# A change to a kernel

A Trainium2 kernel in raw Bass. Each change is traced through the code before it is run; then its result is given, and at the end why.

## The inputs

From the reference program:

~~~python
kernel_name = 'mk_conv_preact_d1_conv_nchw512_f99206'
_drawn_inputs = setup_inputs
def setup_inputs(seed: int = 0):
    np.random.seed(seed)
    _w = jnp.asarray
    def _rec_inputs():
        import jax
        import jax.numpy as jnp
        _gk = jax.random.key(seed)
        x = -8.268e-05 + 0.9999 * jax.random.normal(jax.random.fold_in(_gk, 1), (32, 512, 56, 56), jnp.float32)
        return x
    x = _rec_inputs()
    def _L0_conv_setup():
        import jax, jax.numpy as jnp
        import numpy as np
        N, C, H, W = (32, 512, 56, 56)
        M = 4
        CM = C // M
        K1 = 5
        K2 = 3
        P2 = 512 // 2
        def _dw_conv(f, kern, dil, pad):
            n, cm, h, w = f.shape
            fr = f.reshape(1, n * cm, h, w)
            kr = kern.reshape(n * cm, 1, kern.shape[-2], kern.shape[-1])
            o = jax.lax.conv_general_dilated(fr, kr, window_strides=(1, 1), padding=[(pad, pad), (pad, pad)], rhs_dilation=(dil, dil), feature_group_count=n * cm, dimension_numbers=('NCHW', 'OIHW', 'NCHW'))
            return o.reshape(n, cm, h, w)
        key = jax.random.key(seed)
        ks = jax.random.split(key, 13)
        s = lambda i, shape: jax.random.normal(ks[i], shape, jnp.float32) * 0.05
        return dict(x=jax.random.normal(ks[0], (N, C, H, W), jnp.float32), W_conv=s(1, (CM, C)), b_conv=s(2, (CM,)), wk=s(3, (K1 * K1,)), bk=s(4, (K1 * K1,)), wck=s(5, ()), bck=s(6, ()), wk2=s(7, (K2 * K2,)), bk2=s(8, (K2 * K2,)), wck2=s(9, ()), bck2=s(10, ()), W_fuse=s(11, (P2, CM)), b_fuse=s(12, (P2,)))
    _L0_conv_all = _L0_conv_setup()
    _L0_conv_in = {k: v for k, v in _L0_conv_all.items() if k in ('W_conv', 'b_conv', 'wk', 'bk', 'wck', 'bck', 'wk2', 'bk2', 'wck2', 'bck2', 'W_fuse', 'b_fuse', )}
    del _L0_conv_all
    return {
        "x": x,
        "L0_conv_W_conv": _L0_conv_in["W_conv"],
        "L0_conv_b_conv": _L0_conv_in["b_conv"],
        "L0_conv_wk": _L0_conv_in["wk"],
        "L0_conv_bk": _L0_conv_in["bk"],
        "L0_conv_wck": _L0_conv_in["wck"],
        "L0_conv_bck": _L0_conv_in["bck"],
        "L0_conv_wk2": _L0_conv_in["wk2"],
        "L0_conv_bk2": _L0_conv_in["bk2"],
        "L0_conv_wck2": _L0_conv_in["wck2"],
        "L0_conv_bck2": _L0_conv_in["bck2"],
        "L0_conv_W_fuse": _L0_conv_in["W_fuse"],
        "L0_conv_b_fuse": _L0_conv_in["b_fuse"],
    }
def setup_inputs(seed=0):
    import zlib
    import numpy as np
    out = dict(_drawn_inputs(seed))
    spreads = {}
    factors = {'L0_conv_b_conv': 3.98,
     'L0_conv_wk': 64.0,
     'L0_conv_bk': 39.633,
     'L0_conv_wk2': 200.0,
     'L0_conv_bk2': 200.0}
    for name, (base, spread) in spreads.items():
        noise = np.random.default_rng([zlib.crc32(name.encode()), seed]).standard_normal(out[name].shape)
        drawn = base * np.exp(spread * noise) if base else spread * noise
        out[name] = jnp.asarray(drawn.astype(out[name].dtype))
    for name, factor in factors.items():
        out[name] = (out[name] * factor).astype(out[name].dtype)
    return out
~~~

## The kernel

This version passes the check below. Parts that the changes do not touch are left out, as marked.

~~~python
from contextlib import ExitStack
import concourse.bass as bass
from concourse import mybir
ALU = mybir.AluOpType
ACT = mybir.ActivationFunctionType
AX = mybir.AxisListType
F32 = mybir.dt.float32
F32R = mybir.dt.float32r
F16 = mybir.dt.float16
U32 = mybir.dt.uint32
P = 128
N, C, H, W = 32, 512, 56, 56
CM = 128
CT = C // P
CPG = 16
EPS = 1e-5
K1, K2 = 5, 3
HALO = 2
HW = H * W
GROUP_ROWS = 8
GROUPS = H // GROUP_ROWS
CHUNK = GROUP_ROWS * W
BAND_ROWS = GROUP_ROWS // 2
BAND = BAND_ROWS * W
TILE_ROWS, TILE_COLS = 8, 8
TILE = TILE_ROWS * TILE_COLS
TILES = W // TILE_COLS
WIN_ROWS = TILE_ROWS + 2 * HALO
WIN_COLS = TILE_COLS + 2 * HALO
WIN = WIN_ROWS * WIN_COLS
RING = 2 * GROUPS
AHEAD = RING - 1
CHUNKS = N * GROUPS
CONV_LEAD = 2
ROUND_LEAD = 3
STATS_LEAD = 10
Y_START = 2
BN = 6
VAR_AT = 2 * CT
STEPS_AT = 3 * CT
NORM_STEPS = 6
NORM_FROM = 4
EVEN, ODD = range(2)
SEAM = HALO * W
TOP = 2.0 ** 14
XN_MAX = (CPG * HW) ** 0.5
XN_MEAN_MAX = CPG ** 0.5
TINY = 2.0 ** -60
def window(q):
    left, right = TILE_COLS * q - HALO, TILE_COLS * (q + 1) + HALO
    lo, hi = max(left, 0), min(right, W)
    return lo, hi, lo - left, hi - left
def share(band_row, top, bottom):
    lo = max(-HALO, band_row, top)
    hi = min(-HALO + WIN_ROWS, band_row + BAND_ROWS, bottom)
    return lo - band_row, lo + HALO, hi - lo
def build(nc, x, w_conv, b_conv, wk, bk, wck, bck, wk2, bk2, wck2, bck2, w_fuse, b_fuse, out):
    x_chunks = x.rearrange("n (t p) h w -> n p t (h w)", p=P)
    out_chunks = out.rearrange("n (t p) h w -> n p t (h w)", p=P)
    with ExitStack() as ctx:
        def sb(name, shape, dt=F32):
            return ctx.enter_context(nc.sbuf_tensor(name, shape, dt))
        def banks(name, count=1):
            return ctx.enter_context(nc.psum_tensor(name, [P, 512 * count], F32))
        def sem(name):
            return ctx.enter_context(nc.semaphore(name))
        x_ring = sb("x_ring", [P, CT, RING * CHUNK])
        x_hi = sb("x_hi", [P, 3, CT, CHUNK + 2], F32R)
        x_lo = sb("x_lo", [P, 3, CT, CHUNK + 2], F32R)
        f_pair = sb("f_pair", [P, TILES, 2, TILE])
        fp = sb("fp", [P, 2, TILES * 2 * TILE], F16)
        ft = sb("ft", [P, 3, 2, TILES * CM], F16)
        o_hi = sb("o_hi", [P, 2, 2, BAND], F32R)
        o_lo = sb("o_lo", [P, 2, 2, BAND], F32R)
# ... lines 75 to 81 left out
        KC = 2 * T1 + 2 * T2 + 4
        tap_half = sb("tap_half", [P, T1 + T2])
        tap_rows = [sb("tap_rows1", [P, K1, K1]), sb("tap_rows2", [P, K2, K2])]
        lines = [sb("lines1", [P, K1, WIN_COLS]), sb("lines2", [P, K2, WIN_COLS])]
        band_term = sb("band_term", [P, K1, WIN_COLS])
        wconv_raw = sb("wconv_raw", [P, C])
        wfuse_raw = sb("wfuse_raw", [P, 2, CM])
        wconv_t = sb("wconv_t", [P, CT, CM])
        wn_hi = sb("wn_hi", [P, CT, CM], F32R)
# ... lines 91 to 110 left out
        bconv_scaled = sb("bconv_scaled", [P, 1])
        shift_pair = sb("shift_pair", [P, CT, 2])
        wn = sb("wn", [P, CT, CM])
        wsq = sb("wsq", [P, C])
        wnorm2 = sb("wnorm2", [P, C // CPG])
        wnorm = sb("wnorm", [P, C // CPG])
        wreach = sb("wreach", [P, 1])
# ... lines 118 to 131 left out
        def band_view(b):
            return b[:, 0:2 * BAND].rearrange("p (k r w) -> p k r w", k=2, w=W)
        odd_v, even_v = band_view(odd_bank), band_view(even_bank)
        def band_columns(b):
            return b[:, 0:2 * BAND].rearrange("p (k n) -> p k n", k=2)
        y_halves = y_banks[:, :].rearrange("p (h k n) -> p h k n", h=2, k=2)
        f_all = f_pair[:, :, :, :].rearrange("p q a m -> p (q a m)")
        first_loaded = [sem(f"first_loaded{k}") for k in range(GROUPS)]
        x_loaded = sem("x_loaded")
        y_stored = sem("y_stored")
        params_loaded = sem("params_loaded")
        seam_zeroed = sem("seam_zeroed")
        masks_zeroed = sem("masks_zeroed")
# ... lines 145 to 178 left out
        gf_ready = sem("gf_ready")
        fh_ready = sem("fh_ready")
        fl_ready = sem("fl_ready")
        t_done = sem("t_done")
        windows_read = sem("windows_read")
        sp_paced = sem("sp_paced")
        dve_paced = sem("dve_paced")
# ... lines 186 to 192 left out
        def slot(n):
            return (n % 2) * HW
        def small_slot(j):
            j = j % GROUPS
            return 2 if j == GROUPS - 1 else j % 2
        def group_no(n, j):
            return GROUPS * n + j
        def even_split(g):
            return 2 * g + 1
        def odd_split(g):
            return 2 * g + 2
        def y_no(g, h):
            return 2 * g + h + 1
        def loaded(n, j):
            return 16 * (group_no(n, j) - GROUPS + 1)
        def ahead(j, lead, here, there):
            k = j + lead
            base = there if GROUPS <= k < 2 * GROUPS else here
            return base + (k % GROUPS) * CHUNK
        @block.sync
        def _(sp):
            def load(n, j, signal):
                at = (GROUPS * n + j) * CHUNK
                sp.dma_start(x_ring[:, :, at:at + CHUNK],
                             x_chunks[n, :, :, j * CHUNK:(j + 1) * CHUNK]).then_inc(signal, 16)
            load(0, 0, first_loaded[0])
            sp.dma_start(wconv_raw[:, :], w_conv).then_inc(params_loaded, 16)
            sp.dma_start(wfuse_raw[:, :, :], w_fuse.rearrange("(h p) c -> p h c", p=P)).then_inc(params_loaded, 16)
            sp.dma_start(bconv[:, :], b_conv.rearrange("(p a) -> p a", a=1)).then_inc(params_loaded, 16)
            for h in range(2):
                sp.dma_start(bfuse[:, h:h + 1], b_fuse[h * P:(h + 1) * P].rearrange("(p a) -> p a", a=1))\
                    .then_inc(params_loaded, 16)
            at = 0
            for v, size in ((wk, T1), (bk, T1), (wk2, T2), (bk2, T2), (wck, 1), (bck, 1), (wck2, 1), (bck2, 1)):
                sp.dma_start(taps_row[:, at:at + size], v.rearrange("(a n) -> a n", a=1)).then_inc(params_loaded, 16)
                at += size
            for k in range(1, GROUPS):
                load(0, k, first_loaded[k])
            for k in range(GROUPS, AHEAD):
                load(1, k - GROUPS, x_loaded)
                sp.wait_ge(x_loaded, loaded(1, k - GROUPS))
            START = 16 * (AHEAD - GROUPS)
            sp.sem_inc(y_stored, START)
            def transpose(g, j, first=False):
                sl = small_slot(j)
                sp.wait_ge(fl_ready, g + 1)
                sp.sem_inc(sp_paced, 1)
                if not first:
                    sp.wait_ge(windows_read, g - 1)
                    sp.sem_inc(sp_paced, 1)
                sp.dma_start_transpose(ft[:, sl, :, :].rearrange("p a (q c) -> p (a q) c", c=CM),
                                       fp[:, :, :].rearrange("p a m -> p (a m)")).then_inc(t_done, 16)
            def store(k, loads=True, earlier=True):
                sp.wait_ge(y_added, Y_START + y_no(k + 1, 1))
                sp.sem_inc(sp_paced, 1)
                if earlier:
                    sp.wait_ge(y_stored, 16 * k + START)
                    sp.sem_inc(sp_paced, 1)
                    sp.wait_ge(x_loaded, 16 * k + START if loads else START + 16 * (CHUNKS - AHEAD))
                    sp.sem_inc(sp_paced, 1)
                sp.dma_start(out_chunks[k // GROUPS, :, :, bass.ds(k % GROUPS * CHUNK, CHUNK)],
                             x_ring[:, :, bass.ds((k % RING) * CHUNK, CHUNK)]).then_inc(y_stored, 16)
            def load_ahead(k):
                m = k + AHEAD
                sp.dma_start(x_ring[:, :, bass.ds((m % RING) * CHUNK, CHUNK)],
                             x_chunks[m // GROUPS, :, :, bass.ds(m % GROUPS * CHUNK, CHUNK)]).then_inc(x_loaded, 16)
            def step(n, j, plain):
                g = group_no(n, j)
                if plain or g + CONV_LEAD < CHUNKS:
                    transpose(g + CONV_LEAD, j + CONV_LEAD)
                if plain or g > 0:
                    loads = plain or g - 1 < CHUNKS - AHEAD
                    store(g - 1, loads, plain or g > 1)
                    if loads:
                        load_ahead(g - 1)
            def image(n, plain):
                for j in range(GROUPS):
                    step(n, j, plain)
# ... lines 271 to 274 left out
                image(n, True)
            image(N - 2, False)
            image(N - 1, False)
            store(CHUNKS - 1, loads=False)
            sp.wait_ge(y_stored, START + 16 * CHUNKS)
        @block.gpsimd
        def _(pool):
            pool.memset(ident[:, :], 0.0).then_inc(masks_zeroed, 1)
            pool.memset(place[:, :, :], 0.0).then_inc(masks_zeroed, 1)
            pool.memset(group_avg[:, :], 1.0 / CPG).then_inc(masks_zeroed, 1)
            pool.memset(x_ring[:, :, 2 * HW - SEAM:2 * HW], 0.0).then_inc(seam_zeroed, 1)
            pool.memset(ones[:, :], 1.0).then_inc(masks_ready, 1)
            pool.memset(band_f32[:, :, :], 0.0).then_inc(bands_zeroed, 1)
# ... lines 288 to 297 left out
            pool.affine_select(out=ga, in_=ga, compare_op=ALU.is_ge, fill=0.0, base=0,
                               pattern=[[-CPG, P // CPG], [0, CPG]], channel_multiplier=1).then_inc(masks_zeroed, 1)
            pool.wait_ge(masks_zeroed, 4)
            pool.affine_select(out=ga, in_=ga, compare_op=ALU.is_ge, fill=0.0, base=CPG - 1,
                               pattern=[[CPG, P // CPG], [0, CPG]], channel_multiplier=-1).then_inc(masks_ready, 1)
            def split_x(g, j, at, tiles=range(CT)):
                s = small_slot(j)
                for t in tiles:
                    pool.wait_ge(xh_ready, CT * g + t + 1)
                    pool.tensor_tensor(x_lo[:, s, t, 0:CHUNK], x_ring[:, t, bass.ds(at, CHUNK)],
                                       x_hi[:, s, t, 0:CHUNK].bitcast(F32), ALU.subtract).then_inc(xl_ready, 1)
            def rest_of_f(g):
                pool.wait_ge(fh_ready, g + 1)
                if not isinstance(g, int) or g > 0:
                    pool.wait_ge(t_done, 16 * g)
                pool.tensor_tensor(fp[:, 1, :], f_all, fp[:, 0, :], ALU.subtract).then_inc(fl_ready, 1)
            def split_shift(n):
                s = small_slot(0)
                pair_hi, pair_lo = x_hi[:, s, :, CHUNK:CHUNK + 2], x_lo[:, s, :, CHUNK:CHUNK + 2]
                pool.wait_ge(dev_ready, n + 1)
                pool.sem_inc(paced, 1)
                pool.tensor_scalar(shift_pair[:, :, 0], grp[:, :, 0], -1.0, None, ALU.mult)
                pool.tensor_copy(shift_pair[:, :, 1], dev[:, :]).then_inc(pair_step, 1)
                pool.wait_ge(pair_step, 2 * n + 1)
                pool.sem_inc(paced, 1)
                pool.tensor_copy(pair_hi, shift_pair[:, :, :]).then_inc(pair_step, 1)
                pool.wait_ge(pair_step, 2 * n + 2)
                pool.tensor_tensor(pair_lo, shift_pair[:, :, :], pair_hi.bitcast(F32),
                                   ALU.subtract).then_inc(pair_ready, 1)
            def rest_of_weights(n):
                pool.wait_ge(wnh_ready, n + 1)
                pool.tensor_tensor(wn_lo[:, :, :], wn[:, :, :], wn_hi[:, :, :].bitcast(F32),
                                   ALU.subtract).then_inc(wn_ready, 1)
            def image(n, final):
                here, there = pool.snap(slot(n)), pool.snap(slot(n + 1))
                for j in range(GROUPS):
                    g, k, at = group_no(n, j + ROUND_LEAD), j + ROUND_LEAD, ahead(j, ROUND_LEAD, here, there)
                    if final and k >= GROUPS:
                        pass
                    elif j == NORM_FROM:
                        split_shift(n + 1)
                        split_x(g, k, at)
                        rest_of_weights(n + 1)
                    else:
                        split_x(g, k, at)
                    if not final or j + CONV_LEAD < GROUPS:
                        rest_of_f(group_no(n, j + CONV_LEAD))
            split_x(0, 0, 0)
            steps = [0]
            def link(ins):
                steps[0] += 1
                ins.then_inc(bands_step, 1)
                pool.wait_ge(bands_step, steps[0])
# ... lines 351 to 371 left out
            split_x(1, 1, CHUNK)
            split_shift(0)
            rest_of_weights(0)
            rest_of_f(0)
            split_x(2, 2, 2 * CHUNK)
            rest_of_f(1)
            with pool.Fori(0, N - 1) as n:
                image(n, False)
            image(N - 1, True)
        @block.scalar
        def _(act):
            def root(n):
                act.wait_ge(var_ready, n + 1)
                nc.scalar.activation(std, var[:, :], ACT.Sqrt).then_inc(std_ready, 1)
            def square_deviations(n):
                act.wait_ge(dev_ready, n + 1)
                nc.scalar.activation(dev2[:, :], dev[:, :], ACT.Square).then_inc(dev2_ready, 1)
            def round_weights(n):
                act.wait_ge(wn_step, n + 1)
                nc.scalar.activation(wn_hi[:, :, :], wn[:, :, :], ACT.Copy).then_inc(wnh_ready, 1)
            def image_biases(g, n):
                act.wait_ge(f_done, g + 1)
                pair = f_bank[:, CHUNK:CHUNK + 2]
                nc.scalar.activation(bias_f[:, :], pair[:, 0:1], ACT.Identity,
                                     bias=bconv_scaled[:, 0:1], scale=f_scale[:, 0:1]).then_inc(gain_ready, 1)
                nc.scalar.activation(gain[:, :], pair[:, 1:2], ACT.Relu,
                                     bias=bconv[:, 0:1]).then_inc(gain_ready, 1)
                act.wait_ge(gain_ready, 2 * n + 2)
            def round_x(j, at, tiles):
                for t in tiles:
                    nc.scalar.activation(x_hi[:, small_slot(j), t, 0:CHUNK], x_ring[:, t, bass.ds(at, CHUNK)],
                                         ACT.Copy).then_inc(xh_ready, 1)
            def make_f(g):
                act.wait_ge(f_done, g + 1)
                if not isinstance(g, int) or g > 0:
                    act.wait_ge(fl_ready, g)
                by_rows = f_bank[:, 0:CHUNK].rearrange("p (r q c) -> p q r c", q=TILES, c=TILE_COLS)
                by_tiles = f_pair[:, :, 0, :].rearrange("p q (r c) -> p q r c", c=TILE_COLS)
                nc.scalar.activation(by_tiles, by_rows, ACT.Relu,
                                     bias=bias_f[:, 0:1], scale=f_scale[:, 0:1]).then_inc(f_ready, 1)
            def make_gf(g):
                act.wait_ge(f_ready, g + 1)
                nc.scalar.activation(f_pair[:, :, 1, :], f_pair[:, :, 0, :], ACT.Copy,
                                     scale=gain[:, 0:1]).then_inc(gf_ready, 1)
            def round_f(g):
                act.wait_ge(gf_ready, g + 1)
                if not isinstance(g, int) or g > 0:
                    act.wait_ge(t_done, 16 * g)
                nc.scalar.activation(fp[:, 0, :], f_all, ACT.Copy).then_inc(fh_ready, 1)
            def round_band(b, to):
                nc.scalar.activation(o_hi[:, :, to, :], band_columns(b), ACT.Copy,
                                     scale=o_scale[:, 0:1]).then_inc(oh_ready, 1)
            def step(n, j, here, there, final=False):
                g = group_no(n, j)
                lead, rounds = g + CONV_LEAD, not (final and j + ROUND_LEAD >= GROUPS)
                convs = not (final and j + CONV_LEAD >= GROUPS)
                at = ahead(j, ROUND_LEAD, here, there)
                act.wait_ge(even_done, g + 1)
                round_band(even_bank, EVEN)
                act.wait_ge(odd_done, g + 1)
                round_band(odd_bank, ODD)
                if j == NORM_FROM and not final:
                    square_deviations(n + 1)
                if rounds:
                    if j + ROUND_LEAD >= GROUPS:
                        act.wait_ge(x_loaded, loaded(n + 1, j + ROUND_LEAD - GROUPS))
                    round_x(j + ROUND_LEAD, at, (0, 1))
                    if j == NORM_FROM and not final:
                        root(n + 1)
                    round_x(j + ROUND_LEAD, at, (2, 3))
                if convs:
                    if j + CONV_LEAD == GROUPS:
                        image_biases(lead, n + 1)
                    make_f(lead)
                    make_gf(lead)
                    if j == NORM_FROM and not final:
                        round_weights(n + 1)
                    round_f(lead)
            def image(n, final):
                here, there = act.snap(slot(n)), act.snap(slot(n + 1))
                for j in range(GROUPS):
                    step(n, j, here, there, final)
            act.wait_ge(wnorm2_ready, 1)
            nc.scalar.activation(wnorm[:, :], wnorm2[:, :], ACT.Sqrt).then_inc(wnorm_ready, 1)
            act.wait_ge(first_loaded[0], 16)
            round_x(0, 0, range(CT))
            act.wait_ge(first_loaded[1], 16)
            round_x(1, CHUNK, range(CT))
            square_deviations(0)
            root(0)
            round_weights(0)
            image_biases(0, 0)
            make_f(0)
            make_gf(0)
            round_f(0)
            act.wait_ge(first_loaded[2], 16)
            round_x(2, 2 * CHUNK, range(CT))
            make_f(1)
            make_gf(1)
            round_f(1)
            with act.Fori(0, N - 1) as n:
                image(n, False)
            image(N - 1, True)
            act.wait_ge(even_done, CHUNKS + 1)
            act.wait_ge(y_done, y_no(CHUNKS - 1, 1))
            nc.scalar.activation(o_hi[:, :, EVEN, 0:SEAM], band_columns(even_bank)[:, :, 0:SEAM],
                                 ACT.Copy, scale=o_scale[:, 0:1]).then_inc(oh_ready, 1)
        @block.vector
        def _(dve):
            links = [0]
            def link(ins):
                links[0] += 1
                ins.then_inc(dve_chain, 1)
                dve.wait_ge(dve_chain, links[0])
            nc.vector.memset(pace[:, :], 0.0).then_inc(y_added, Y_START)
            nc.vector.memset(even_bank[:, :], 0.0).then_inc(seam_zeroed, 1)
            dve.wait_ge(place_ready, 2)
            nc.vector.tensor_reduce(row_place[:, :], place[:, :, :], AX.X, ALU.add).then_inc(places_ready, 1)
            nc.vector.tensor_reduce(col_place[:, :], place[:, :, :].rearrange("p r c -> p c r"),
                                    AX.X, ALU.add).then_inc(places_ready, 1)
            def channel_stats(at, k, tiles=range(CT)):
                for t in tiles:
                    ins = nc.vector.bn_stats(stats[:, t, bass.ds(BN * k, BN)], x_ring[:, t, bass.ds(at, CHUNK)])
                return ins
            dve.wait_ge(first_loaded[0], 16)
            channel_stats(0, 0)
            dve.wait_ge(setup_mm, 1)
            link(nc.vector.tensor_copy(taps[:, :], small_bank[:, 0:KC]))
            s = 2 * T1 + 2 * T2
# ... lines 501 to 504 left out
                                             taps[:, k + 1:k + 2], ALU.mult, ALU.add))
            nc.vector.tensor_copy(tap_half[0:TILE, :], tap_coef[0:TILE, 0, :])
            link(nc.vector.tensor_copy(tap_half[TILE:P, :], tap_coef[TILE:P, 1, :]))
            link(nc.vector.tensor_tensor(wsq[:, :], wconv_raw[:, :], wconv_raw[:, :], ALU.mult))
            nc.vector.tensor_reduce(wnorm2[:, :], wsq[:, :].rearrange("p (g e) -> p g e", e=CPG),
                                    AX.X, ALU.add).then_inc(wnorm2_ready, 1)
            link(nc.vector.tensor_scalar(babs[:, :], bconv[:, :], -1.0, None, ALU.mult))
            link(nc.vector.tensor_tensor(babs[:, :], babs[:, :], bconv[:, :], ALU.max))
            dve.wait_ge(wnorm_ready, 1)
            link(nc.vector.tensor_reduce(wreach[:, :], wnorm[:, :], AX.X, ALU.add))
            link(nc.vector.tensor_scalar(bound[:, 0:1], wreach[:, :], XN_MEAN_MAX, babs[:, 0:1], ALU.mult, ALU.add))
# ... lines 516 to 536 left out
            ins.then_inc(coef_ready, 1)
            dve.wait_ge(setup_mm, 2)
            nc.vector.tensor_copy(wconv_t[:, :, :],
                                  y_banks[:, 0:CT * CM].rearrange("p (t o) -> p t o", t=CT)).then_inc(wconv_ready, 1)
            dve.wait_ge(setup_mm, 3)
            link(nc.vector.tensor_copy(wfuse_t[:, :, :],
                                       y_banks[:, 512:512 + 2 * P].rearrange("p (h o) -> p h o", h=2)))
            link(nc.vector.tensor_copy(wfuse_hi[:, :, :], wfuse_t[:, :, :]))
            nc.vector.tensor_tensor(wfuse_lo[:, :, :], wfuse_t[:, :, :], wfuse_hi[:, :, :].bitcast(F32),
                                    ALU.subtract).then_inc(wfuse_ready, 1)
            def small(ins, n, k):
                ins.then_inc(norm_step, 1)
                dve.wait_ge(norm_step, NORM_STEPS * n + k)
            def norm_channels(n):
                dve.wait_ge(stats_done, n + 1)
                nc.vector.memset(pace[:, :], 0.0)
                for t in range(CT):
                    ins = nc.vector.bn_aggr(chan[:, t, :], stats[:, t, :])
                ins.then_inc(chan_ready, 1)
            def norm_deviations(n):
                dve.wait_ge(grp_done, 2 * n + 1)
                small(nc.vector.tensor_copy(grp[:, :, :], small_bank[:, 0:2 * CT].rearrange("p (t s) -> p t s", s=2)),
                      n, 1)
                nc.vector.tensor_tensor(dev[:, :], chan[:, :, 0], grp[:, :, 0], ALU.subtract).then_inc(dev_ready, 1)
            def norm_variance(n):
                dve.wait_ge(grp_done, 2 * n + 2)
                nc.vector.scalar_tensor_tensor(var[:, :], small_bank[:, VAR_AT:VAR_AT + CT], EPS, grp[:, :, 1],
                                               ALU.add, ALU.add).then_inc(var_ready, 1)
            def norm_weights(n):
                dve.wait_ge(std_ready, n + 1)
                nc.vector.reciprocal(rstd[:, :], std)
                small(nc.vector.reciprocal(rstd2, std), n, 2)
                small(nc.vector.tensor_tensor(newton, rstd[:, :], rstd2, ALU.mult), n, 3)
                small(nc.vector.tensor_tensor(newton, var[:, :], newton, ALU.mult), n, 4)
                small(nc.vector.tensor_scalar(newton, newton, -0.5, 1.5, ALU.mult, ALU.add), n, 5)
                small(nc.vector.tensor_tensor(rvec, rstd[:, :], newton, ALU.mult), n, 6)
                factors = rvec.rearrange("p (t a) -> p t a", a=1).broadcast_to([P, CT, CM])
                nc.vector.tensor_tensor(wn[:, :, :], wconv_t[:, :, :], factors, ALU.mult).then_inc(wn_step, 1)
            for j in range(1, GROUPS):
                dve.wait_ge(first_loaded[j], 16)
                ins = channel_stats(j * CHUNK, j)
            ins.then_inc(stats_done, 1)
            norm_channels(0)
            norm_deviations(0)
            norm_variance(0)
            norm_weights(0)
            dve.wait_ge(lines_ready, 1)
            dve.wait_ge(bands_zeroed, 1)
            rows1 = band_f32[:, 0, :].rearrange("p (r c) -> p r c", c=WIN_COLS)
            for row in range(TILE_ROWS):
                acc = rows1[:, row:row + K1, :]
                link(nc.vector.scalar_tensor_tensor(acc, lines[0][:, :, :], row_place[:, row:row + 1],
                                                    acc, ALU.mult, ALU.add))
            dve.wait_ge(bands2_ready, 1)
            link(nc.vector.tensor_copy(band_hi[:, :, :], band_f32[:, :, :]))
            nc.vector.tensor_tensor(band_lo[:, :, :], band_f32[:, :, :], band_hi[:, :, :],
                                    ALU.subtract).then_inc(bands_ready, 1)
            def rest_of_band(b, to, value):
                dve.wait_ge(oh_ready, value)
                nc.vector.scalar_tensor_tensor(o_lo[:, :, to, :], band_columns(b), o_scale[:, 0:1],
                                               o_hi[:, :, to, :].bitcast(F32),
                                               ALU.mult, ALU.subtract).then_inc(ol_ready, 1)
            def add_y(g, h, at, before=None):
                dve.wait_ge(y_done, y_no(g, h))
                parts = ([(before, 0, SEAM), (at, SEAM, CHUNK)] if before is not None else [(at, 0, CHUNK)])
                for start, lo, hi in parts:
                    xs = x_ring[:, h:h + 3:2, bass.ds(start, hi - lo)]
                    ins = nc.vector.scalar_tensor_tensor(xs, y_halves[:, h, :, lo:hi], bfuse[:, h:h + 1], xs,
                                                         ALU.add, ALU.add)
                ins.then_inc(y_added, 1)
            def step(n, j, here, there, stats_on, norms):
                g = group_no(n, j)
                at, before = ((here, there + HW - SEAM) if j == 0 else (here + j * CHUNK - SEAM, None))
                k = (j + STATS_LEAD) % GROUPS
                image_ahead = n + (j + STATS_LEAD) // GROUPS
                stats_at = (there if j + STATS_LEAD < 2 * GROUPS else here) + k * CHUNK
                if norms and j == NORM_FROM:
                    norm_deviations(n + 1)
                rest_of_band(even_bank, EVEN, even_split(g))
                rest_of_band(odd_bank, ODD, odd_split(g))
                if norms and j == NORM_FROM:
                    norm_variance(n + 1)
                if stats_on:
                    dve.wait_ge(x_loaded, loaded(image_ahead, k))
                    dve.sem_inc(dve_paced, 1)
                    channel_stats(stats_at, k, (0,))
                if norms and j == NORM_FROM:
                    norm_weights(n + 1)
                elif stats_on:
                    channel_stats(stats_at, k, (1, 2))
                add_y(g, 0, at, before)
                if stats_on:
                    ins = channel_stats(stats_at, k, (1, 2, 3) if norms and j == NORM_FROM else (3,))
                    if k == GROUPS - 1:
                        ins.then_inc(stats_done, 1)
                if norms and j == NORM_FROM - 1:
                    norm_channels(n + 1)
                add_y(g, 1, at, before)
            def image(n, later):
                here, there = dve.snap(slot(n)), dve.snap(slot(n + 1))
                for j in range(GROUPS):
                    stats_on = (j + STATS_LEAD) // GROUPS <= later
                    step(n, j, here, there, stats_on, later > 0)
            for k in range(STATS_LEAD - GROUPS):
                dve.wait_ge(x_loaded, loaded(1, k))
                channel_stats(HW + k * CHUNK, k)
            with dve.Fori(0, N - 2) as n:
                image(n, 2)
            image(N - 2, 1)
            image(N - 1, 0)
            last = slot(N - 1) + HW - SEAM
            dve.wait_ge(oh_ready, even_split(CHUNKS))
            nc.vector.scalar_tensor_tensor(o_lo[:, :, EVEN, 0:SEAM], band_columns(even_bank)[:, :, 0:SEAM],
                                           o_scale[:, 0:1], o_hi[:, :, EVEN, 0:SEAM].bitcast(F32),
                                           ALU.mult, ALU.subtract).then_inc(ol_ready, 1)
            for h in range(2):
                dve.wait_ge(y_done, y_no(CHUNKS, h))
                xs = x_ring[:, h:h + 3:2, last:last + SEAM]
                nc.vector.scalar_tensor_tensor(
# ... lines 656 to 658 left out
        def _(pe):
            def three(dst, w, m, start, stop):
                nc.tensor.matmul(dst, w[0], m[0], start=start, stop=False)
                nc.tensor.matmul(dst, w[0], m[1], start=False, stop=False)
                return nc.tensor.matmul(dst, w[1], m[0], start=False, stop=stop)
            pe.wait_ge(params_loaded, 16 * 13)
            pe.wait_ge(masks_ready, 3)
            nc.tensor.matmul(small_bank[:, 0:KC], ones[0:1, :], taps_row[:, :], start=True, stop=True)\
                .then_inc(setup_mm, 1)
# ... lines 668 to 674 left out
            def average_channels(n):
                pe.wait_ge(chan_ready, n + 1)
                nc.tensor.matmul(small_bank[:, 0:2 * CT], group_avg[:, :], chan[:, :, :],
                                 start=True, stop=True).then_inc(grp_done, 1)
            def average_deviations(n):
                pe.wait_ge(dev2_ready, n + 1)
                nc.tensor.matmul(small_bank[:, VAR_AT:VAR_AT + CT], group_avg[:, :], dev2[:, :],
                                 start=True, stop=True).then_inc(grp_done, 1)
            def conv_in(g, j, first_of=None, between=None):
# ... lines 684 to 697 left out
                ins.then_inc(f_done, 1)
            def bands(view, band_row, j, fresh=False):
                top = 0 if j == 0 else -HALO
                bottom = GROUP_ROWS if j == GROUPS - 1 else GROUP_ROWS + HALO
                to_row, win_row, rows = share(band_row, top, bottom)
                s = small_slot(j)
                for q in range(TILES):
                    lo, hi, c0, c1 = window(q)
                    dst = view[:, :, to_row:to_row + rows, lo:hi]
                    fh, fl = [ft[:, s, a, q * CM:(q + 1) * CM] for a in range(2)]
                    bh, bl = [v[:, :, :].rearrange("p k (r c) -> p k r c", c=WIN_COLS)
                                       [:, :, win_row:win_row + rows, c0:c1] for v in (band_hi, band_lo)]
                    nc.tensor.matmul(dst, fh, bh, start=fresh and q == 0, stop=False, skip_group_check=True)
                    nc.tensor.matmul(dst, fh, bl, start=False, stop=False, skip_group_check=True)
                    ins = nc.tensor.matmul(dst, fl, bh, start=False, stop=q == TILES - 1, skip_group_check=True)
                return ins
            def fuse(g, h):
                if h == 0:
                    pe.wait_ge(ol_ready, odd_split(g))
                pe.wait_ge(y_added, Y_START + y_no(g, h) - 2)
                for k in range(2):
                    m = [o[:, k, :, :].rearrange("p s n -> p (s n)") for o in (o_hi, o_lo)]
                    ins = three(y_halves[:, h, k, 0:CHUNK], (wfuse_hi[:, h, :], wfuse_lo[:, h, :]), m, True, True)
                ins.then_inc(y_done, 1)
            def step(n, j, final=False):
                g = group_no(n, j)
                norm = j == NORM_FROM and not final
                more = not (final and j + CONV_LEAD >= GROUPS)
                lead = g + CONV_LEAD
                pe.wait_ge(t_done, 16 * (g + 1))
                bands(even_v, -HALO, j).then_inc(even_done, 1)
                bands(odd_v, BAND_ROWS - HALO, j, fresh=True).then_inc(odd_done, 1)
                if more:
                    conv_in(lead, j + CONV_LEAD, n + 1 if j + CONV_LEAD == GROUPS else None, n + 1 if norm else None)
                fuse(g, 0)
                ins = bands(even_v, 2 * BAND_ROWS - HALO, j, fresh=True)
                ins.then_inc(windows_read, 1)
                if final and j == GROUPS - 1:
                    pe.wait_ge(windows_read, CHUNKS)
                    pe.sem_inc(even_done, 1)
                fuse(g, 1)
                if j == NORM_FROM - 1 and not final:
                    average_channels(n + 1)
            def image(n, final):
                for j in range(GROUPS):
                    step(n, j, final)
# ... lines 744 to 746 left out
            conv_in(1, 1)
            pe.wait_ge(wfuse_ready, 1)
            pe.wait_ge(bands_ready, 1)
            pe.wait_ge(seam_zeroed, 2)
            with pe.Fori(0, N - 1) as n:
                image(n, False)
            image(N - 1, True)
            pe.wait_ge(ol_ready, even_split(CHUNKS))
            pe.wait_ge(y_added, Y_START + y_no(CHUNKS - 1, 1))
            for h in range(2):
                m = [o[:, :, EVEN, 0:SEAM] for o in (o_hi, o_lo)]
                three(y_halves[:, h, 0, 0:2 * SEAM], (wfuse_hi[:, h, :], wfuse_lo[:, h, :]), m, True, True).then_inc(y_done, 1)
_INS = ["x"] + ["L0_conv_" + k for k in
                ("W_conv", "b_conv", "wk", "bk", "wck", "bck", "wk2", "bk2", "wck2", "bck2", "W_fuse", "b_fuse")]
def kernel(**inputs):
# ... lines 762 to 767 left out
    for name in _INS:
# ... lines 769 to 771 left out
        args.append(nc.dram_tensor(f"in_{name}_dram", a.shape, _mybir.dt.from_np(a.dtype), kind="ExternalInput").ap())
    shape = tuple(inputs["x"].shape)
    args.append(nc.dram_tensor("out_0_dram", shape, _mybir.dt.float32, kind="ExternalOutput").ap())
# ... lines 775 to 778 left out
~~~

## The check

Each version is built for the chip and then run in the instruction-level simulator with its race detector on. The run must end, and the outputs must be finite and agree with the reference within bounds. A version can fail by a data race, a semaphore race, a deadlock, NaN or inf, wrong values, a read of memory that it has not written, or a refusal by the build. The simulator fills memory that was never written with NaN and refuses most reads of bytes that still belong to an earlier tile.

## Change 1, to the kernel above

~~~diff
--- before.py
+++ after.py
@@ -68,7 +68,7 @@
         x_hi = sb("x_hi", [P, 3, CT, CHUNK + 2], F32R)
         x_lo = sb("x_lo", [P, 3, CT, CHUNK + 2], F32R)
         f_pair = sb("f_pair", [P, TILES, 2, TILE])
-        fp = sb("fp", [P, 2, TILES * 2 * TILE], F16)
+        fp = sb("fp", [P, 3, 2, TILES * 2 * TILE], F16)
         ft = sb("ft", [P, 3, 2, TILES * CM], F16)
         o_hi = sb("o_hi", [P, 2, 2, BAND], F32R)
         o_lo = sb("o_lo", [P, 2, 2, BAND], F32R)
@@ -84,7 +84,7 @@
         tap_rows = [sb("tap_rows1", [P, K1, K1]), sb("tap_rows2", [P, K2, K2])]
         lines = [sb("lines1", [P, K1, WIN_COLS]), sb("lines2", [P, K2, WIN_COLS])]
         band_term = sb("band_term", [P, K1, WIN_COLS])
-        wconv_raw = sb("wconv_raw", [P, C])
+        wconv_raw = ft[:, 2, :, :].rearrange("p a m -> p (a m)")[:, 0:2 * C].bitcast(F32)
         wfuse_raw = sb("wfuse_raw", [P, 2, CM])
         wconv_t = sb("wconv_t", [P, CT, CM])
         wn_hi = sb("wn_hi", [P, CT, CM], F32R)
@@ -111,7 +111,7 @@
         bconv_scaled = sb("bconv_scaled", [P, 1])
         shift_pair = sb("shift_pair", [P, CT, 2])
         wn = sb("wn", [P, CT, CM])
-        wsq = sb("wsq", [P, C])
+        wsq = wn[:, :, :].rearrange("p t o -> p (t o)")
         wnorm2 = sb("wnorm2", [P, C // CPG])
         wnorm = sb("wnorm", [P, C // CPG])
         wreach = sb("wreach", [P, 1])
@@ -136,9 +136,8 @@
             return b[:, 0:2 * BAND].rearrange("p (k n) -> p k n", k=2)
         y_halves = y_banks[:, :].rearrange("p (h k n) -> p h k n", h=2, k=2)
         f_all = f_pair[:, :, :, :].rearrange("p q a m -> p (q a m)")
-        first_loaded = [sem(f"first_loaded{k}") for k in range(GROUPS)]
-        x_loaded = sem("x_loaded")
-        y_stored = sem("y_stored")
+        x_loaded = [sem(f"x_loaded{k}") for k in range(GROUPS)]
+        y_stored = [sem(f"y_stored{k}") for k in range(GROUPS)]
         params_loaded = sem("params_loaded")
         seam_zeroed = sem("seam_zeroed")
         masks_zeroed = sem("masks_zeroed")
@@ -179,7 +178,7 @@
         gf_ready = sem("gf_ready")
         fh_ready = sem("fh_ready")
         fl_ready = sem("fl_ready")
-        t_done = sem("t_done")
+        t_done = [sem(f"t_done{k}") for k in range(3)]
         windows_read = sem("windows_read")
         sp_paced = sem("sp_paced")
         dve_paced = sem("dve_paced")
@@ -195,6 +194,8 @@
         def small_slot(j):
             j = j % GROUPS
             return 2 if j == GROUPS - 1 else j % 2
+        def turned(n, j):
+            return 16 * (n + 1) if j == GROUPS - 1 else 16 * (GROUPS // 2 * n + j // 2 + 1)
         def group_no(n, j):
             return GROUPS * n + j
         def even_split(g):
@@ -203,20 +204,20 @@
             return 2 * g + 2
         def y_no(g, h):
             return 2 * g + h + 1
-        def loaded(n, j):
-            return 16 * (group_no(n, j) - GROUPS + 1)
+        def images(n):
+            return 16 * (n + 1)
         def ahead(j, lead, here, there):
             k = j + lead
             base = there if GROUPS <= k < 2 * GROUPS else here
             return base + (k % GROUPS) * CHUNK
         @block.sync
         def _(sp):
-            def load(n, j, signal):
+            def load(n, j):
                 at = (GROUPS * n + j) * CHUNK
                 sp.dma_start(x_ring[:, :, at:at + CHUNK],
-                             x_chunks[n, :, :, j * CHUNK:(j + 1) * CHUNK]).then_inc(signal, 16)
-            load(0, 0, first_loaded[0])
-            sp.dma_start(wconv_raw[:, :], w_conv).then_inc(params_loaded, 16)
+                             x_chunks[n, :, :, j * CHUNK:(j + 1) * CHUNK]).then_inc(x_loaded[j], 16)
+            load(0, 0)
+            sp.dma_start(wconv_raw, w_conv).then_inc(params_loaded, 16)
             sp.dma_start(wfuse_raw[:, :, :], w_fuse.rearrange("(h p) c -> p h c", p=P)).then_inc(params_loaded, 16)
             sp.dma_start(bconv[:, :], b_conv.rearrange("(p a) -> p a", a=1)).then_inc(params_loaded, 16)
             for h in range(2):
@@ -227,12 +228,9 @@
                 sp.dma_start(taps_row[:, at:at + size], v.rearrange("(a n) -> a n", a=1)).then_inc(params_loaded, 16)
                 at += size
             for k in range(1, GROUPS):
-                load(0, k, first_loaded[k])
+                load(0, k)
             for k in range(GROUPS, AHEAD):
-                load(1, k - GROUPS, x_loaded)
-                sp.wait_ge(x_loaded, loaded(1, k - GROUPS))
-            START = 16 * (AHEAD - GROUPS)
-            sp.sem_inc(y_stored, START)
+                load(1, k - GROUPS)
             def transpose(g, j, first=False):
                 sl = small_slot(j)
                 sp.wait_ge(fl_ready, g + 1)
@@ -241,30 +239,31 @@
                     sp.wait_ge(windows_read, g - 1)
                     sp.sem_inc(sp_paced, 1)
                 sp.dma_start_transpose(ft[:, sl, :, :].rearrange("p a (q c) -> p (a q) c", c=CM),
-                                       fp[:, :, :].rearrange("p a m -> p (a m)")).then_inc(t_done, 16)
-            def store(k, loads=True, earlier=True):
+                                       fp[:, sl, :, :].rearrange("p a m -> p (a m)")).then_inc(t_done[sl], 16)
+            def store(n, j):
+                k = group_no(n, j)
                 sp.wait_ge(y_added, Y_START + y_no(k + 1, 1))
                 sp.sem_inc(sp_paced, 1)
-                if earlier:
-                    sp.wait_ge(y_stored, 16 * k + START)
+                sp.dma_start(out_chunks[k // GROUPS, :, :, bass.ds(k % GROUPS * CHUNK, CHUNK)],
+                             x_ring[:, :, bass.ds((k % RING) * CHUNK, CHUNK)]).then_inc(y_stored[j], 16)
+            def load_ahead(n, j):
+                k = group_no(n, j)
+                m = k + AHEAD
+                if not isinstance(k, int) or k > 0:
+                    sp.wait_ge(y_stored[j - 1], images(n if j > 0 else n - 1))
                     sp.sem_inc(sp_paced, 1)
-                    sp.wait_ge(x_loaded, 16 * k + START if loads else START + 16 * (CHUNKS - AHEAD))
-                    sp.sem_inc(sp_paced, 1)
-                sp.dma_start(out_chunks[k // GROUPS, :, :, bass.ds(k % GROUPS * CHUNK, CHUNK)],
-                             x_ring[:, :, bass.ds((k % RING) * CHUNK, CHUNK)]).then_inc(y_stored, 16)
-            def load_ahead(k):
-                m = k + AHEAD
                 sp.dma_start(x_ring[:, :, bass.ds((m % RING) * CHUNK, CHUNK)],
-                             x_chunks[m // GROUPS, :, :, bass.ds(m % GROUPS * CHUNK, CHUNK)]).then_inc(x_loaded, 16)
+                             x_chunks[m // GROUPS, :, :, bass.ds(m % GROUPS * CHUNK, CHUNK)])\
+                    .then_inc(x_loaded[(j + AHEAD) % GROUPS], 16)
             def step(n, j, plain):
                 g = group_no(n, j)
                 if plain or g + CONV_LEAD < CHUNKS:
                     transpose(g + CONV_LEAD, j + CONV_LEAD)
                 if plain or g > 0:
-                    loads = plain or g - 1 < CHUNKS - AHEAD
-                    store(g - 1, loads, plain or g > 1)
-                    if loads:
-                        load_ahead(g - 1)
+                    before = (n, j - 1) if j > 0 else (n - 1, GROUPS - 1)
+                    store(*before)
+                    if plain or g - 1 < CHUNKS - AHEAD:
+                        load_ahead(*before)
             def image(n, plain):
                 for j in range(GROUPS):
                     step(n, j, plain)
@@ -275,8 +274,9 @@
                 image(n, True)
             image(N - 2, False)
             image(N - 1, False)
-            store(CHUNKS - 1, loads=False)
-            sp.wait_ge(y_stored, START + 16 * CHUNKS)
+            store(N - 1, GROUPS - 1)
+            for j in range(GROUPS):
+                sp.wait_ge(y_stored[j], images(N - 1))
         @block.gpsimd
         def _(pool):
             pool.memset(ident[:, :], 0.0).then_inc(masks_zeroed, 1)
@@ -306,11 +306,10 @@
                     pool.wait_ge(xh_ready, CT * g + t + 1)
                     pool.tensor_tensor(x_lo[:, s, t, 0:CHUNK], x_ring[:, t, bass.ds(at, CHUNK)],
                                        x_hi[:, s, t, 0:CHUNK].bitcast(F32), ALU.subtract).then_inc(xl_ready, 1)
-            def rest_of_f(g):
+            def rest_of_f(g, j):
+                s = small_slot(j)
                 pool.wait_ge(fh_ready, g + 1)
-                if not isinstance(g, int) or g > 0:
-                    pool.wait_ge(t_done, 16 * g)
-                pool.tensor_tensor(fp[:, 1, :], f_all, fp[:, 0, :], ALU.subtract).then_inc(fl_ready, 1)
+                pool.tensor_tensor(fp[:, s, 1, :], f_all, fp[:, s, 0, :], ALU.subtract).then_inc(fl_ready, 1)
             def split_shift(n):
                 s = small_slot(0)
                 pair_hi, pair_lo = x_hi[:, s, :, CHUNK:CHUNK + 2], x_lo[:, s, :, CHUNK:CHUNK + 2]
@@ -341,7 +340,7 @@
                     else:
                         split_x(g, k, at)
                     if not final or j + CONV_LEAD < GROUPS:
-                        rest_of_f(group_no(n, j + CONV_LEAD))
+                        rest_of_f(group_no(n, j + CONV_LEAD), j + CONV_LEAD)
             split_x(0, 0, 0)
             steps = [0]
             def link(ins):
@@ -372,9 +371,9 @@
             split_x(1, 1, CHUNK)
             split_shift(0)
             rest_of_weights(0)
-            rest_of_f(0)
+            rest_of_f(0, 0)
             split_x(2, 2, 2 * CHUNK)
-            rest_of_f(1)
+            rest_of_f(1, 1)
             with pool.Fori(0, N - 1) as n:
                 image(n, False)
             image(N - 1, True)
@@ -413,11 +412,9 @@
                 act.wait_ge(f_ready, g + 1)
                 nc.scalar.activation(f_pair[:, :, 1, :], f_pair[:, :, 0, :], ACT.Copy,
                                      scale=gain[:, 0:1]).then_inc(gf_ready, 1)
-            def round_f(g):
+            def round_f(g, j):
                 act.wait_ge(gf_ready, g + 1)
-                if not isinstance(g, int) or g > 0:
-                    act.wait_ge(t_done, 16 * g)
-                nc.scalar.activation(fp[:, 0, :], f_all, ACT.Copy).then_inc(fh_ready, 1)
+                nc.scalar.activation(fp[:, small_slot(j), 0, :], f_all, ACT.Copy).then_inc(fh_ready, 1)
             def round_band(b, to):
                 nc.scalar.activation(o_hi[:, :, to, :], band_columns(b), ACT.Copy,
                                      scale=o_scale[:, 0:1]).then_inc(oh_ready, 1)
@@ -434,7 +431,7 @@
                     square_deviations(n + 1)
                 if rounds:
                     if j + ROUND_LEAD >= GROUPS:
-                        act.wait_ge(x_loaded, loaded(n + 1, j + ROUND_LEAD - GROUPS))
+                        act.wait_ge(x_loaded[j + ROUND_LEAD - GROUPS], images(n + 1))
                     round_x(j + ROUND_LEAD, at, (0, 1))
                     if j == NORM_FROM and not final:
                         root(n + 1)
@@ -446,16 +443,16 @@
                     make_gf(lead)
                     if j == NORM_FROM and not final:
                         round_weights(n + 1)
-                    round_f(lead)
+                    round_f(lead, j + CONV_LEAD)
             def image(n, final):
                 here, there = act.snap(slot(n)), act.snap(slot(n + 1))
                 for j in range(GROUPS):
                     step(n, j, here, there, final)
             act.wait_ge(wnorm2_ready, 1)
             nc.scalar.activation(wnorm[:, :], wnorm2[:, :], ACT.Sqrt).then_inc(wnorm_ready, 1)
-            act.wait_ge(first_loaded[0], 16)
+            act.wait_ge(x_loaded[0], images(0))
             round_x(0, 0, range(CT))
-            act.wait_ge(first_loaded[1], 16)
+            act.wait_ge(x_loaded[1], images(0))
             round_x(1, CHUNK, range(CT))
             square_deviations(0)
             root(0)
@@ -463,12 +460,12 @@
             image_biases(0, 0)
             make_f(0)
             make_gf(0)
-            round_f(0)
-            act.wait_ge(first_loaded[2], 16)
+            round_f(0, 0)
+            act.wait_ge(x_loaded[2], images(0))
             round_x(2, 2 * CHUNK, range(CT))
             make_f(1)
             make_gf(1)
-            round_f(1)
+            round_f(1, 1)
             with act.Fori(0, N - 1) as n:
                 image(n, False)
             image(N - 1, True)
@@ -493,7 +490,7 @@
                 for t in tiles:
                     ins = nc.vector.bn_stats(stats[:, t, bass.ds(BN * k, BN)], x_ring[:, t, bass.ds(at, CHUNK)])
                 return ins
-            dve.wait_ge(first_loaded[0], 16)
+            dve.wait_ge(x_loaded[0], images(0))
             channel_stats(0, 0)
             dve.wait_ge(setup_mm, 1)
             link(nc.vector.tensor_copy(taps[:, :], small_bank[:, 0:KC]))
@@ -505,8 +502,8 @@
                                              taps[:, k + 1:k + 2], ALU.mult, ALU.add))
             nc.vector.tensor_copy(tap_half[0:TILE, :], tap_coef[0:TILE, 0, :])
             link(nc.vector.tensor_copy(tap_half[TILE:P, :], tap_coef[TILE:P, 1, :]))
-            link(nc.vector.tensor_tensor(wsq[:, :], wconv_raw[:, :], wconv_raw[:, :], ALU.mult))
-            nc.vector.tensor_reduce(wnorm2[:, :], wsq[:, :].rearrange("p (g e) -> p g e", e=CPG),
+            link(nc.vector.tensor_tensor(wsq, wconv_raw, wconv_raw, ALU.mult))
+            nc.vector.tensor_reduce(wnorm2[:, :], wsq.rearrange("p (g e) -> p g e", e=CPG),
                                     AX.X, ALU.add).then_inc(wnorm2_ready, 1)
             link(nc.vector.tensor_scalar(babs[:, :], bconv[:, :], -1.0, None, ALU.mult))
             link(nc.vector.tensor_tensor(babs[:, :], babs[:, :], bconv[:, :], ALU.max))
@@ -573,7 +570,7 @@
                 factors = rvec.rearrange("p (t a) -> p t a", a=1).broadcast_to([P, CT, CM])
                 nc.vector.tensor_tensor(wn[:, :, :], wconv_t[:, :, :], factors, ALU.mult).then_inc(wn_step, 1)
             for j in range(1, GROUPS):
-                dve.wait_ge(first_loaded[j], 16)
+                dve.wait_ge(x_loaded[j], images(0))
                 ins = channel_stats(j * CHUNK, j)
             ins.then_inc(stats_done, 1)
             norm_channels(0)
@@ -617,7 +614,7 @@
                 if norms and j == NORM_FROM:
                     norm_variance(n + 1)
                 if stats_on:
-                    dve.wait_ge(x_loaded, loaded(image_ahead, k))
+                    dve.wait_ge(x_loaded[k], images(image_ahead))
                     dve.sem_inc(dve_paced, 1)
                     channel_stats(stats_at, k, (0,))
                 if norms and j == NORM_FROM:
@@ -638,7 +635,7 @@
                     stats_on = (j + STATS_LEAD) // GROUPS <= later
                     step(n, j, here, there, stats_on, later > 0)
             for k in range(STATS_LEAD - GROUPS):
-                dve.wait_ge(x_loaded, loaded(1, k))
+                dve.wait_ge(x_loaded[k], images(1))
                 channel_stats(HW + k * CHUNK, k)
             with dve.Fori(0, N - 2) as n:
                 image(n, 2)
@@ -724,7 +721,7 @@
                 norm = j == NORM_FROM and not final
                 more = not (final and j + CONV_LEAD >= GROUPS)
                 lead = g + CONV_LEAD
-                pe.wait_ge(t_done, 16 * (g + 1))
+                pe.wait_ge(t_done[small_slot(j)], turned(n, j))
                 bands(even_v, -HALO, j).then_inc(even_done, 1)
                 bands(odd_v, BAND_ROWS - HALO, j, fresh=True).then_inc(odd_done, 1)
                 if more:
~~~

### Trace

1. Hunks in order.
   - `fp` gains three slots: `[P, 3, 2, 896]` F16.
   - `wconv_raw` becomes an F32 view of `ft` slot 2; `wsq` becomes a view of `wn`.
   - `first_loaded[7]`, `x_loaded` and `y_stored` become `x_loaded[7]` and `y_stored[7]`; `t_done` becomes three.
   - `turned` and `images` replace the old counts.
   - `load` signals `x_loaded[j]`; the prologue loads of image 1 lose their `sp.wait_ge(x_loaded, ...)`, and the `START` offset goes.
   - `transpose` reads `fp[:, sl]` and signals `t_done[sl]`.
   - `store` loses its `y_stored` and `x_loaded` waits; `load_ahead` gains a wait on `y_stored[j - 1]`. The end waits on all seven.
   - `rest_of_f` and `round_f` take `j`, write a slot, and lose the `t_done` wait.
   - ScalarE and VectorE waits on loads are renamed; PE waits `t_done[small_slot(j)]`.

2. Shapes. `ft` slot 2 is 2*896 = 1792 F16; `[:, 0:1024]` bitcast gives 512 F32 = C. It starts 2*3584 = 7168 bytes into `ft`, a multiple of 4. `fp[:, sl]` flattens to 1792 columns, as before, and its slot stride of 3584 bytes is a multiple of 32, so the transpose's alignment is kept. `wn` is 4*128 = 512 F32, as `wsq` needs. `ft` and `wn` are defined above their views. Space grows by 7168 - 4096 = 3072 bytes; the total cannot be formed because declarations are left out.

3. Can the transpose into `ft` slot 2 overwrite `wconv_raw` too early? The first slot 2 user is group 6. `transpose(6, 6)` waits `windows_read` at 5, after PE has run groups 0 to 4. VectorE's `wsq` read precedes `wnorm2_ready`, then `wnorm_ready` and the weights that PE consumes. The PE lines that read `wconv_raw` are left out, but `setup_mm` 2 precedes the copy to `wconv_t`, on which the weights rest. The alias closes on these chains.

4. Does `wsq` in `wn` collide with `norm_weights(0)`? The reduce of `wsq` signals `wnorm2_ready`; ScalarE then signals `wnorm_ready`, for which VectorE waits before it goes on to write `wn`. No other printed reader touches `wn` before `wn_step`. Closed.

5. May `round_f` now write `fp` while a transpose still reads it? In step g ScalarE first passes `act.wait_ge(even_done, g + 1)`. PE signals that only after its wait on `t_done` for group g. `round_f(g + 2)` writes the slot of j + 2. At j = 0, slot 0 was last used by group g itself, already turned. At j = 4 the target is slot 2, last used seven groups before the target. At j = 5 the target is the next image's group 0 in slot 0, last used by j = 4, group g - 1. At j = 6 it is slot 1, last used by j = 5. The prologue writes slots 0 and 1 once each. `rest_of_f` follows `fh_ready`, so it inherits the order.

6. Are the `t_done` counts right? Slot 0 takes j = 0, 2, 4: image 0 expects 16, 32, 48 and image 1 expects 64, matching `16 * (3 * n + j // 2 + 1)`. Slot 1 takes j = 1, 3, 5 and gives the same values. Slot 2 expects 16*(n+1); in image 31 that is 512. Can two transposes on one semaphore be in flight? Group g + 2 is issued after `windows_read` reaches g + 1, which PE signals after it waited for group g's transpose. They are ordered. All come from SP, so the Trainium skill's DMA page, which warns of transposes on two different streams, raises nothing here.

7. Does the loads' slot reuse hold without the old waits in `store`? `load_ahead(n, j)` writes ring chunk (k + 13) % 14 = (k - 1) % 14. It waits `y_stored[j - 1]` at `images(n)`; at j = 0 the index is -1, that is 6, with `images(n - 1)`. That is exactly the store of k - 1. For k = 0 the target chunk 13 holds only the zeroed seam, and SP has just waited for `y_added` through group 1. The signal index (j + 13) % 7 is j - 1, or 6 at j = 0: right.

8. Do `y_stored` waits see mixed increments? Store (n, j) is awaited at the next `load_ahead` before store (n + 1, j). After k = 210 no load follows, so stores (30, j) and (31, j) may overlap. The only later wait is for 512, the sum of all 32 stores, which needs every increment. This closes by the total.

9. Now `x_loaded` in the prologue. SP issues `load(0, 0)`, the thirteen parameter loads, then

   `for k in range(1, GROUPS): load(0, k)`
   `for k in range(GROUPS, AHEAD): load(1, k - GROUPS)`

   with no wait anywhere. For index 0 the first load adds 16 and `load(1, 0)` adds another 16 on the same `x_loaded[0]`. Both can be in flight at once. The same holds for indices 1 to 5; index 6 has only one load in the prologue.

10. Who waits on the intermediate value? ScalarE: `act.wait_ge(x_loaded[0], images(0))`, with `images(0)` = 16, and likewise for indices 1 and 2. VectorE: `dve.wait_ge(x_loaded[0], images(0))` and the loop over `x_loaded[j]`, j = 1 to 6. Is 16 then proof that image 0's chunk landed? The Trainium skill's DMA page says that each DMA engine adds its own share when it finishes, and that with two DMAs in flight on one semaphore a wait for 16*(k+1) can be met by early shares of the later one. So 9 increments of `load(0, 0)` and 7 of `load(1, 0)` would meet it.

11. Does anything order the two loads? Issue from one SP queue does not: that page states that completion is not FIFO per issuing engine. Nothing on SP between them waits on `x_loaded` or on a consumer; the first SP wait after the loads that is printed is in `transpose`, on `fl_ready`. The removed code closed this with seven `first_loaded` semaphores for image 0 and a wait after each image 1 load. Both guards went together.

12. Does the steady loop share the fault? The image 2 load for index 0 is issued after `y_added` for group 2, and VectorE waited for `x_loaded[0]` at 32 before its loop. The earlier load is therefore known to have landed. The same chain carries later images, so the fault is confined to the prologue.

13. Remaining waits: VectorE's `images(1)` = 32 needs both prologue loads in full. Every renamed semaphore has an incrementer, and no cycle of waits appears in the printed lines.

14. Weighing. The new `fp` slots, the transpose counts, the two aliases and the store order hold on the printed lines. What remains is the pair of unordered increments on `x_loaded[0]` to `x_loaded[5]` against waits for 16. It exists on every schedule as a missing order, and is met at the first ScalarE or VectorE wait for image 0, before any value could be compared. The data hazard on `x_ring` is its consequence. The forecast is a semaphore race in the prologue.

Verdict before the run: it fails with a semaphore race (chance of passing: 13 in 100).

### Result

The version failed with a semaphore race.

~~~text
SemaphoreRace: SP (I-72) increments semaphore 100:x_loaded0 from 16 to 32 and is not ordered after DVE (I-1639)'s wait for it >= 16, which can be met by SP (I-52) (incremented it to 16) and also by this update: on hardware the wait may pass after either.
~~~

## Trying a fix

Steps 9 to 11 found it. SP (I-52) is `load(0, 0)`; thirteen parameter loads and six more chunks later, SP (I-72) is `load(1, 0)`, taking `x_loaded0` from 16 to 32. DVE (I-1639) waits for 16. Indices 1 to 5 share the slip.

~~~diff
--- before.py
+++ after.py
@@ -231,4 +231,5 @@
                 load(0, k)
             for k in range(GROUPS, AHEAD):
+                sp.wait_ge(x_loaded[k - GROUPS], images(0))
                 load(1, k - GROUPS)
             def transpose(g, j, first=False):
~~~

Each image 1 load of the prologue is now issued only after its semaphore's first 16 has arrived, so its increment is ordered after those that the waits for 16 counted. All six shared indices are covered. The new waits depend only on DMAs already issued, so they add no cycle; counts and space stay unchanged. Later loads are ordered through `y_added`. The remaining risk is a second fault, in the aliases or left-out lines, that this stop hid. Chance of passing: 88 in 100.

The patched version passed the check.

The run confirms that ordering each image 1 load after its image 0 counterpart removes the race, and no second fault showed; the patched version was not run on a chip. The patch cures the fault. It gives up the overlap of each image 1 load with the image 0 load on its semaphore. Seven separate semaphores for image 0 would be another place to mend. One run tested all six indices together.

## Why change 1 failed

An increment that a wait did not count is safe when it is ordered after the wait or after the increments that the wait counted; here it was neither. The Trainium skill's DMA page gives the ground: engines post their shares separately. On a chip `channel_stats(0, 0)` or `round_x` could read part of a chunk that has not landed. Before the change `first_loaded` kept image 0's counts apart, and SP waited after each image 1 load.

The trace in hindsight. The forecast was right, and steps 9 to 11 decided it. Step 3 rested partly on left-out PE lines for the read of `wconv_raw`. The patched version keeps the three `fp` slots, both aliases, the `t_done` counts and the store order, and it passed; so the simulator accepts what steps 2 to 8 closed, and it settles nothing about the chip. Step 12's steady-loop chain is kept there with the same counts, and passed too.

To carry over. When a change merges per-transfer DMA semaphores into one reused semaphore and drops the waits between issues, check, in the prologue and in the loop, each wait for less than the final total: a DMA whose increment that wait does not count must be ordered after the counted increments have all arrived or after the wait has passed. DMAs whose increments only a wait for their common total counts may overlap, as the last stores of step 8 do.
